# A change to a kernel

A Trainium2 kernel in Tile for eight cores. Each change is traced through the code before it is run; then its result is given, and at the end why.

## The inputs

From the reference program:

~~~python
kernel_name = 'mk_xattn_ffn_d1_seqx_r2_544798'
~~~

The reference program's inputs, by name, type and shape, before any split over the cores:

~~~text
x: bfloat16 [16, 256, 2048]
ctx_4096: bfloat16 [16, 256, 2048]
L0_xattn_Wq: bfloat16 [512, 256]
L0_xattn_Wk: bfloat16 [512, 256]
L0_xattn_Wv: bfloat16 [512, 256]
L0_xattn_Wo: bfloat16 [256, 512]
L0_xattn_bo: bfloat16 [256]
L0_xattn_g: bfloat16 [1, 256, 1]
L0_ffn_gate_w: bfloat16 [8, 2048]
L0_ffn_lora_A: bfloat16 [8, 64, 2048]
L0_ffn_lora_B: bfloat16 [8, 2048, 64]
~~~

## The kernel

This version passes the check below.

~~~python
from contextlib import ExitStack
import concourse.bass as bass
import concourse.tile as tile
from concourse import mybir
from concourse.kernels.custom_comms.operand import get_peer_info
from concourse.libnrt import ArmIdentity
ALU = mybir.AluOpType
ACTF = mybir.ActivationFunctionType
BF = mybir.dt.bfloat16
F32 = mybir.dt.float32
X = mybir.AxisListType.X
NODE = 128
CORES = ("core_a", "core_b", "hbm")
N = 2048
def input_shard_spec():
    return {
        "x": (CORES, None, None),
        "ctx_4096": (CORES, None, None),
        "L0_ffn_lora_A": (CORES, None, None),
        "L0_ffn_lora_B": (None, CORES, None),
    }
def _pa_by_logical():
    arms = [ArmIdentity(k, n=NODE) for k in range(NODE)]
    return {a.logical: a.pa for a in arms}
def kernel(tc, ins, outs):
    with ExitStack() as es:
        _kernel(es, tc, ins, outs)
def _kernel(es, tc, ins, outs):
    nc = tc.nc
    out = outs[0]
    groups = [list(range(8))]
    x_in, c_in = ins["x"], ins["ctx_4096"]
    es.enter_context(nc.allow_low_precision("bf16 compute"))
    pa_of = _pa_by_logical()
    cst = es.enter_context(tc.sbuf_pool(name="cst", bufs=1))
    wk = es.enter_context(tc.sbuf_pool(name="wk", bufs=1))
    psp = es.enter_context(tc.psum_pool(name="psp", bufs=1))
    dr = es.enter_context(tc.tile_pool(name="dr", bufs=1, space=bass.MemoryType.DRAM))
    V, T, G_, S_ = nc.vector, nc.tensor, nc.gpsimd, nc.scalar
    def psum(tag, bufs, shape=(128, 512), dt=F32):
        return psp.tile(list(shape), dt, tag=tag, name=tag, bufs=bufs)
    def big():
        return psum("ps", 5)
    def aux(shape, dt):
        return psum("aux", 1, shape, dt)
    S_.preload_act_table_set("natural_log_exp_and_others")
    st0 = wk.tile([128, 8192], BF, tag="E", name="st0", bufs=2)
    bt = [dict() for _ in range(2)]
    def load_w(k, name, rows):
        t = st0[:, k * 1024:(k + 1) * 1024].rearrange("p (t c) -> p t c", t=rows // 128)
        nc.sync.dma_start(out=t, in_=ins[name].rearrange("(t p) c -> p t c", p=128))
        return t
    def load_nat(d, key, src):
        t = wk.tile([128, 2, N], BF, tag="nat", name=key, bufs=2)
        for cc in range(2):
            nc.sync.dma_start(out=t[:, cc], in_=src[cc * 128:(cc + 1) * 128, :])
        d[key] = t
    def load_y(d, key, src):
        t = wk.tile([128, 8, 512], BF, tag="Y", name=key, bufs=2)
        for a in range(4):
            nc.sync.dma_start(
                out=t[32 * a:32 * a + 32],
                in_=src[:, a * 512:(a + 1) * 512].rearrange("(b i) n -> i b n", i=32),
            )
        d[key] = t
    wk_n = load_w(0, "L0_xattn_Wk", 512)
    load_nat(bt[0], "ctx", c_in[0])
    wq_n = load_w(1, "L0_xattn_Wq", 512)
    load_nat(bt[0], "x", x_in[0])
    load_y(bt[0], "cY", c_in[0])
    load_y(bt[0], "xY", x_in[0])
    wv_n = load_w(2, "L0_xattn_Wv", 512)
    wo_n = load_w(3, "L0_xattn_Wo", 256)
    a_sb = st0[0:64, 4096:6144]
    nc.sync.dma_start(out=a_sb, in_=ins["L0_ffn_lora_A"][0])
    b_sb = wk.tile([128, 2, 8, 64], BF, tag="MT", name="b_sb", bufs=2)
    for k in range(2):
        nc.sync.dma_start(out=b_sb[:, k], in_=ins["L0_ffn_lora_B"][:, k * 128:(k + 1) * 128, :].rearrange("e p r -> p e r"))
    g_sb = st0[0:8, 6144:8192]
    nc.sync.dma_start(out=g_sb, in_=ins["L0_ffn_gate_w"][:, :])
    borow = cst.tile([1, 256], BF, name="borow")
    nc.sync.dma_start(out=borow[:], in_=ins["L0_xattn_bo"].rearrange("(o c) -> o c", o=1))
    grow = cst.tile([1, 256], BF, name="grow")
    nc.sync.dma_start(out=grow[:], in_=ins["L0_xattn_g"].rearrange("a c b -> a (c b)"))
    identf = cst.tile([128, 128], F32, name="identf")
    G_.memset(identf[:], 1.0)
    G_.affine_select(
        out=identf[:], in_=identf[:], pattern=[[-1, 128]], compare_op=ALU.is_equal,
        fill=0.0, base=0, channel_multiplier=1,
    )
    ident = cst.tile([128, 128], BF, name="ident")
    V.tensor_copy(ident[:], identf[:])
    sel = cst.tile([128, 4, 128], BF, name="sel")
    G_.memset(sel[:], 0.0)
    for t in range(4):
        for hh in range(2):
            G_.memset(sel[64 * hh:64 * hh + 64, t].rearrange("p (k e) -> p k e", e=8)[:, :, 2 * t + hh], 1.0)
    onesr = cst.tile([1, 128], BF, name="onesr")
    G_.memset(onesr[:], 1.0)
    onesc = cst.tile([128, 1], BF, name="onesc")
    G_.memset(onesc[:], 1.0)
    ind0 = cst.tile([1, 128], BF, name="ind0")
    G_.memset(ind0[:], 0.0)
    G_.memset(ind0[:, 0:64], 1.0)
    mhalf = cst.tile([128, 16], F32, name="mhalf")
    G_.memset(mhalf[:], -0.5)
    iota8 = cst.tile([128, 8], F32, name="iota8")
    G_.iota(iota8[:], [[1, 8]], base=0, channel_multiplier=0, allow_small_or_imprecise_dtypes=True)
    ones128 = cst.tile([128, 128], BF, name="ones128")
    G_.memset(ones128[:], 1.0)
    bd = cst.tile([128, 4, 128], BF, name="bd")
    G_.memset(bd[:], 0.0)
    x1t = []
    for b in range(2):
        t = cst.tile([128, 16, 2, 144], BF, name=f"x1t{b}")
        x1t.append(t)
    def transp_w(src, nt, nc_, name):
        p = aux([128, nc_, nt * 128], BF)
        for cc in range(nc_):
            for t in range(nt):
                T.transpose(p[:, cc, t * 128:(t + 1) * 128], src[:, t, cc * 128:(cc + 1) * 128], ident[:])
        o = cst.tile([128, nc_, nt * 128], BF, name=name)
        V.tensor_copy(o[:], p[:])
        return o
    wkT = transp_w(wk_n, 4, 2, "wkT")
    env = {"wqT": transp_w(wq_n, 4, 2, "wqT")}
    def prep_q():
        p = aux([128, 4, 128], BF)
        for t in range(4):
            T.transpose(p[:, t, :], sel[:, t, :], ident[:])
        bsel = cst.tile([128, 4, 128], BF, name="bsel")
        V.tensor_scalar(out=bsel[:], in0=p[:], scalar1=0.25, scalar2=None, op0=ALU.mult)
        env["bsel"] = bsel
    def prep_vo():
        env["wvT"] = transp_w(wv_n, 4, 2, "wvT")
        env["woT"] = transp_w(wo_n, 2, 4, "woT")
        bo8 = cst.tile([1, 256], BF, name="bo8")
        V.tensor_scalar(out=bo8[:], in0=borow[:], scalar1=8.0, scalar2=None, op0=ALU.mult)
        env["bo8"] = bo8
        gbc = cst.tile([128, 256], BF, name="gbc")
        pg = aux([128, 256], F32)
        T.matmul(pg[:], lhsT=onesr[:], rhs=grow[:], start=True, stop=True)
        V.tensor_scalar(out=gbc[:], in0=pg[:], scalar1=16.0, scalar2=None, op0=ALU.mult)
        env["gbc"] = gbc
    AT = cst.tile([128, 8, 17, 64], BF, name="AT")
    BT = cst.tile([128, 8, 4, 256], BF, name="BT")
    def prep_ab():
        ag_p = wk.tile([128, 2, 16, 4, 32], BF, tag="xT", name="ag_p", bufs=1)
        a_p, g_p = ag_p[0:64, 0], ag_p[0:8, 1]
        at_loc = cst.tile([128, 17, 64], BF, name="at_loc")
        p = aux([128, 16, 64], BF)
        V.tensor_copy(a_p.rearrange("r m a j -> r a m j"), a_sb.rearrange("r (a m j) -> r a m j", a=4, j=32))
        for m in range(16):
            T.transpose(p[:, m, :], a_p[:, m].rearrange("r a j -> r (a j)"), ident[0:64, 0:64])
        G_.memset(at_loc[:, 16, :], 0.0)
        V.tensor_copy(at_loc[:, 0:16, :], p[:])
        p = aux([1, 64], F32)
        for m in range(16):
            T.matmul(p[:], lhsT=onesc[:], rhs=at_loc[:, m, :], start=m == 0, stop=m == 15)
        V.tensor_copy(at_loc[0:1, 16, :], p[:])
        b_loc = cst.tile([128, 4, 256], BF, name="b_loc")
        p = aux([128, 4, 256], BF)
        for k in range(2):
            for t in range(4):
                T.transpose(p[:, t, k * 128:(k + 1) * 128], b_sb[:, k, 2 * t:2 * t + 2, :].rearrange("p e r -> p (e r)"), ident[:])
        V.tensor_copy(b_loc[:], p[:])
        with tc.collective(replica_groups=groups, shared_outs=[AT[:], BT[:]], sems=1) as cc:
            (s0,) = cc.sems
            i1 = cc.remote_dma_broadcast_einops(
                AT[:].rearrange("p r m c -> p r (m c)"), at_loc[:].rearrange("p m c -> p (m c)"), remote_sem=s0, repeat="R p f -> S p R f")
            i2 = cc.remote_dma_broadcast_einops(
                BT[:].rearrange("p r t c -> p r (t c)"), b_loc[:].rearrange("p t c -> p (t c)"), remote_sem=s0, repeat="R p f -> S p R f")
            cc.wait_inc(s0, i1 + i2, acquire=[AT[:], BT[:]])
        gw = cst.tile([128, 16, 9], BF, name="gw")
        p = aux([128, 16, 8], BF)
        V.tensor_copy(g_p.rearrange("r m a j -> r a m j"), g_sb.rearrange("r (a m j) -> r a m j", a=4, j=32))
        for m in range(16):
            T.transpose(p[:, m, :], g_p[:, m].rearrange("r a j -> r (a j)"), ident[0:8, 0:8])
        G_.memset(gw[:], 1.0)
        V.tensor_copy(gw[:, :, 0:8], p[:])
        for b in range(2):
            for ct in range(2):
                G_.tensor_copy(x1t[b][:, :, ct, 128:137], gw[:])
        sgb = cst.tile([128, 8], F32, name="sgb")
        p = aux([128, 8], F32)
        for m in range(16):
            T.matmul(p[:], lhsT=ones128[:], rhs=gw[:, m, 0:8], start=m == 0, stop=m == 15)
        V.tensor_copy(sgb[:], p[:])
        env["sgb"] = sgb
    def prep_sab():
        sab = cst.tile([128, 512], F32, name="sab")
        p = aux([128, 512], F32)
        T.matmul(p[:].rearrange("p (e r) -> p e r", e=8), lhsT=onesr[:], rhs=AT[0:1, :, 16, :], start=True, stop=True)
        V.tensor_copy(sab[:], p[:])
        env["sab"] = sab
    def stage1(d, first):
        ctx, x = d["ctx"], d["x"]
        cv = wk.tile([128, 2, 16, 4, 32], BF, tag="cv", name="cv")
        for cc_ in range(2):
            for h in range(2):
                o = cv[:, cc_, 8 * h:8 * h + 8].rearrange("p m a j -> p a m j")
                i = ctx[:, cc_].rearrange("p (a m j) -> p a m j", a=4, j=32)[:, :, 8 * h:8 * h + 8]
                if first and h == 1:
                    S_.activation(out=o, in_=i, func=ACTF.Copy)
                else:
                    V.tensor_copy(o, i)
        ek = wk.tile([128, 16, 512], BF, tag="E", name="ek", bufs=2)
        for m in range(16):
            p = big()
            for cc_ in range(2):
                T.matmul(p[:], lhsT=cv[:, cc_, m].rearrange("p a j -> p (a j)"), rhs=wkT[:, cc_, :], start=cc_ == 0, stop=cc_ == 1)
            S_.activation(out=ek[:, m, :], in_=p[:], func=ACTF.Exp)
            if m == 3:
                mv = wk.tile([128, 2, 2], F32, tag="mv", name="mv", bufs=2)
                for cc_ in range(2):
                    st = wk.tile([128, 4, 6], F32, tag="st", name="st", bufs=2)
                    for k in range(4):
                        V.bn_stats(st[:, k, :], x[:, cc_, k * 512:(k + 1) * 512])
                    V.bn_aggr(mv[:, cc_, :], st[:])
                rs = wk.tile([128, 2], F32, tag="rs", name="rs", bufs=2)
                V.tensor_scalar(out=rs[:], in0=mv[:, :, 1], scalar1=1e-5, scalar2=None, op0=ALU.add)
                G_.tensor_tensor(out=rs[:], in0=rs[:], in1=mhalf[:, 0:2], op=ALU.pow)
                mu2 = wk.tile([128, 2, 2], BF, tag="mu2", name="mu2", bufs=2)
                V.tensor_scalar(out=mu2[:, :, 0], in0=mv[:, :, 0], scalar1=-1.0, scalar2=None, op0=ALU.mult)
                V.scalar_tensor_tensor(out=mu2[:, :, 1], in0=mv[:, :, 0], scalar=-1.0, in1=mu2[:, :, 0], op0=ALU.mult, op1=ALU.subtract)
                wqs = wk.tile([128, 2, 512], BF, tag="wqs", name="wqs", bufs=2)
                for cc_ in range(2):
                    V.tensor_scalar(out=wqs[:, cc_, :], in0=env["wqT"][:, cc_, :], scalar1=rs[:, cc_:cc_ + 1], scalar2=None, op0=ALU.mult)
                cT = wk.tile([128, 16, 258], BF, tag="cT", name="cT")
                G_.memset(cT[:, :, 256:258], 1.0)
                for h in range(2):
                    V.transpose(
                        out=cT[:, 8 * h:8 * h + 8, 0:256].rearrange("p m (b i) -> p b m i", i=32),
                        in_=d["cY"][:, :, 256 * h:256 * h + 256].rearrange("p b (m j) -> p b m j", j=32),
                    )
            yield 2
        pb = aux([128, 4, 2], F32)
        for t in range(4):
            for cc_ in range(2):
                T.matmul(pb[:, t, :], lhsT=wqs[:, cc_, t * 128:(t + 1) * 128], rhs=mu2[:, cc_, :], start=cc_ == 0, stop=cc_ == 1)
        bq = wk.tile([128, 4], F32, tag="bq", name="bq", bufs=2)
        V.tensor_reduce(out=bq[:], in_=pb[:], axis=X, op=ALU.add)
        e = wk.tile([128, 4, 16, 4, 32], BF, tag="E", name="e", bufs=2)
        for a in range(4):
            for t in range(4):
                p = big()
                for cc_ in range(2):
                    T.matmul(p[:], lhsT=wqs[:, cc_, t * 128:(t + 1) * 128], rhs=x[:, cc_, a * 512:(a + 1) * 512], start=cc_ == 0, stop=cc_ == 1)
                S_.activation(out=e[:, t, :, a, :], in_=p[:].rearrange("p (m j) -> p m j", j=32), func=ACTF.Exp, bias=bq[:, t:t + 1])
                if first and (a, t) == (0, 3):
                    prep_q()
                    prep_vo()
                if first and (a, t) == (1, 3):
                    prep_ab()
                yield 2
        pS = psum("pG", 1)
        for t in range(4):
            for a in range(4):
                T.matmul(pS[32 * a:32 * a + 32, :], lhsT=sel[:, t, 0:32], rhs=e[:, t, :, a, :], start=t == 0, stop=t == 3)
        l = wk.tile([128, 512], F32, tag="l", name="l")
        S_.activation(out=l[:], in_=pS[:], func=ACTF.Ln)
        r = wk.tile([128, 512], BF, tag="r", name="r")
        S_.activation(out=r[:], in_=l[:], func=ACTF.Exp, scale=-1.0)
        yield 4
        GT = wk.tile([128, 2, 512], BF, tag="GT", name="GT")
        rz = wk.tile([128, 4], F32, tag="rz", name="rz", bufs=2)
        for t in range(4):
            p = big()
            for m in range(16):
                T.matmul(p[:, 0:257], lhsT=ek[:, m, t * 128:(t + 1) * 128], rhs=cT[:, m, 0:257], start=m == 0, stop=m == 15)
                if m % 4 == 3:
                    yield 2
            V.reciprocal(rz[:, t:t + 1], p[:, 256:257])
            gs = wk.tile([128, 256], BF, tag="gs", name="gs", bufs=2)
            V.tensor_scalar(out=gs[:], in0=p[:, 0:256], scalar1=rz[:, t:t + 1], scalar2=None, op0=ALU.mult)
            p2 = aux([128, 2, 128], BF)
            for cc_ in range(2):
                T.transpose(p2[:, cc_, :], gs[:, cc_ * 128:(cc_ + 1) * 128], ident[:])
            V.tensor_copy(GT[:, :, t * 128:(t + 1) * 128], p2[:])
            pr = [big() for _ in range(4)]
            for a in range(4):
                T.matmul(pr[a][:], lhsT=env["bsel"][32 * a:32 * a + 32, t, :], rhs=r[32 * a:32 * a + 32, :], start=True, stop=True)
            for a in range(4):
                V.tensor_tensor(out=e[:, t, :, a, :], in0=e[:, t, :, a, :], in1=pr[a][:].rearrange("p (m j) -> p m j", j=32), op=ALU.mult)
            yield 1
        d["e"] = e
        p = aux([128, 4, 128], F32)
        for t in range(4):
            for cc_ in range(2):
                T.matmul(p[:, t, :], lhsT=env["wvT"][:, cc_, t * 128:(t + 1) * 128], rhs=GT[:, cc_, t * 128:(t + 1) * 128], start=cc_ == 0, stop=cc_ == 1)
        V.tensor_copy(bd[0:64, :, 0:64], p[0:64, :, 0:64])
        V.tensor_copy(bd[64:128, :, 64:128], p[64:128, :, 64:128])
        MT = wk.tile([128, 4, 256], BF, tag="MT", name="MT", bufs=2)
        for h in range(2):
            p = aux([128, 2, 256], F32)
            for k in range(2):
                t = 2 * h + k
                T.matmul(p[:, k, :], lhsT=bd[:, t, :], rhs=env["woT"][:, t, :], start=True, stop=t != 0)
                if t == 0:
                    T.matmul(p[:, k, :], lhsT=ind0[:], rhs=env["bo8"][:], start=False, stop=True)
            V.tensor_scalar(out=MT[:, 2 * h:2 * h + 2, :], in0=p[:], scalar1=0.125, scalar2=None, op0=ALU.mult)
        d["MT"] = MT
        yield 3
    land0 = dr.tile([2, 2, 8, 128, 1024], BF, name="land0")
    def open_landing(b):
        if b == 0:
            slots = [[[land0[ct, h, r] for r in range(1, 8)] for h in range(2)] for ct in range(2)]
            whole = [land0[:]]
        else:
            tiles = [wk.tile([128, 8, 1024], BF, tag="E", name=f"lE{k}", bufs=2) for k in range(2)]
            tiles += [wk.tile([128, 4, 1024], BF, tag="nat", name=f"lN{k}", bufs=2) for k in range(2)]
            tiles.append(wk.tile([128, 4, 1024], BF, tag="cv", name="lC"))
            flat = [t[:, k] for t in tiles for k in range(t.shape[1])]
            slots = [[flat[14 * ct + 7 * h:14 * ct + 7 * h + 7] for h in range(2)] for ct in range(2)]
            whole = [t[:] for t in tiles]
        es2 = ExitStack()
        tcc = es2.enter_context(tc.collective(replica_groups=groups, shared_outs=whole, sems=4, alternate_barrier_sems=True))
        return es2, tcc, slots
    out_v = out.rearrange("(r b) c (a h n) -> b h r c a n", b=2, a=4, h=2)
    def stage2(b):
        d = bt[b]
        e, MT, x1 = d["e"], d["MT"], x1t[b]
        xT = wk.tile([128, 16, 256], BF, tag="xT", name="xT", bufs=1)
        for h in range(4):
            V.transpose(
                out=xT[:, 4 * h:4 * h + 4].rearrange("p m (b i) -> p b m i", i=32),
                in_=d["xY"][:, :, 128 * h:128 * h + 128].rearrange("p b (m j) -> p b m j", j=32),
            )
        acc = [None, None]
        def a_mm(ct, m):
            if m == 0:
                acc[ct] = (psum("pA", 1), psum("pG", 1))
            pA, pG = acc[ct]
            T.matmul(pG[:, 0:137], lhsT=x1[:, m, ct, 0:128], rhs=x1[:, m, ct, 0:137], start=m == 0, stop=m == 15)
            T.matmul(pA[:], lhsT=x1[:, m, ct, 0:128], rhs=AT[:, :, m, :], start=m == 0, stop=m == 15)
        LAG = 3
        for k in range(8 + LAG):
            if k < 8:
                p = big()
                for h in range(2):
                    for t in range(4):
                        T.matmul(p[:, h * 256:(h + 1) * 256], lhsT=e[:, t, 2 * k + h].rearrange("p a j -> p (a j)"), rhs=MT[:, t, :], start=t == 0, stop=t == 3)
                ss = wk.tile([128, 2], F32, tag="ss", name="ss", bufs=4)
                for h in range(2):
                    junk = wk.tile([128, 256], BF, tag="junk", name="junk", bufs=2)
                    S_.activation(out=junk[:], in_=p[:, h * 256:(h + 1) * 256], func=ACTF.Square, accum_out=ss[:, h:h + 1])
                V.tensor_scalar(out=ss[:], in0=ss[:], scalar1=1e-24, scalar2=None, op0=ALU.max)
                G_.tensor_tensor(out=ss[:], in0=ss[:], in1=mhalf[:, 0:2], op=ALU.pow)
                tt = wk.tile([128, 2, 256], BF, tag="tt", name="tt", bufs=3)
                for h in range(2):
                    V.scalar_tensor_tensor(out=tt[:, h, :], in0=p[:, h * 256:(h + 1) * 256], scalar=ss[:, h:h + 1], in1=env["gbc"][:], op0=ALU.mult, op1=ALU.mult)
                V.tensor_tensor(out=x1[:, 2 * k:2 * k + 2, :, 0:128], in0=tt[:].rearrange("p h (c q) -> p h c q", c=2),
                                in1=xT[:, 2 * k:2 * k + 2, :].rearrange("p h (c q) -> p h c q", c=2), op=ALU.add)
                yield 4
            if k >= LAG:
                for h in range(2):
                    a_mm(0, 2 * (k - LAG) + h)
                yield 2.6
        if b == 0:
            prep_sab()
        gate = [None, None]
        def gating(ct):
            pA, pG = acc[ct]
            sgb, sab = env["sgb"], env["sab"]
            sm = wk.tile([128, 64], F32, tag="sm", name="sm", bufs=2)
            nm, var, rstd = sm[:, 0:1], sm[:, 1:2], sm[:, 2:3]
            V.tensor_scalar(out=nm, in0=pG[:, 136:137], scalar1=-1.0 / N, scalar2=None, op0=ALU.mult)
            hc = wk.tile([128, 512], BF, tag="hc", name="hc", bufs=1)
            V.scalar_tensor_tensor(out=hc[:], in0=sab[:], scalar=nm, in1=pA[:], op0=ALU.mult, op1=ALU.add)
            dg = wk.tile([128, 128], BF, tag="dg", name="dg", bufs=1)
            V.scalar_tensor_tensor(out=dg[:], in0=pG[:, 0:128], scalar=1.0 / N, in1=identf[:], op0=ALU.mult, op1=ALU.mult, accum_out=var)
            lg = sm[:, 8:16]
            V.scalar_tensor_tensor(out=lg, in0=sgb[:], scalar=nm, in1=pG[:, 128:136], op0=ALU.mult, op1=ALU.add)
            V.tensor_tensor(out=sm[:, 3:4], in0=nm, in1=nm, op=ALU.mult)
            V.tensor_tensor(out=var, in0=var, in1=sm[:, 3:4], op=ALU.subtract)
            V.tensor_scalar(out=var, in0=var, scalar1=0.0, scalar2=1e-5, op0=ALU.max, op1=ALU.add)
            S_.activation(out=rstd, in_=var, func=ACTF.Ln)
            S_.activation(out=rstd, in_=rstd, func=ACTF.Exp, scale=-0.5)
            mx = sm[:, 16:24]
            V.max(out=mx, in_=lg)
            ix = wk.tile([128, 8], mybir.dt.uint32, tag="ix", name="ix", bufs=2)
            V.max_index(out=ix[:], in_max=mx, in_values=lg)
            ixf = sm[:, 24:32]
            V.tensor_copy(ixf, ix[:])
            V.tensor_tensor(out=sm[:, 4:5], in0=mx[:, 1:2], in1=mx[:, 0:1], op=ALU.subtract)
            S_.activation(out=sm[:, 4:5], in_=sm[:, 4:5], func=ACTF.Exp, scale=rstd)
            V.tensor_scalar(out=sm[:, 5:6], in0=sm[:, 4:5], scalar1=1.0, scalar2=None, op0=ALU.add)
            V.reciprocal(sm[:, 5:6], sm[:, 5:6])
            V.tensor_tensor(out=sm[:, 5:6], in0=sm[:, 5:6], in1=rstd, op=ALU.mult)
            V.tensor_tensor(out=sm[:, 6:7], in0=sm[:, 5:6], in1=sm[:, 4:5], op=ALU.mult)
            w = sm[:, 32:40]
            V.tensor_scalar(out=w, in0=iota8[:], scalar1=ixf[:, 0:1], scalar2=sm[:, 5:6], op0=ALU.is_equal, op1=ALU.mult)
            V.tensor_scalar(out=sm[:, 40:48], in0=iota8[:], scalar1=ixf[:, 1:2], scalar2=sm[:, 6:7], op0=ALU.is_equal, op1=ALU.mult)
            V.tensor_tensor(out=w, in0=w, in1=sm[:, 40:48], op=ALU.add)
            hw = wk.tile([128, 512], BF, tag="hw", name="hw", bufs=2)
            V.tensor_tensor(out=hw[:].rearrange("p (e r) -> p e r", e=8), in0=hc[:].rearrange("p (e r) -> p e r", e=8),
                            in1=w.unsqueeze(2).broadcast_to([128, 8, 64]), op=ALU.mult)
            gate[ct] = hw
        gating(0)
        es2, tcc, slots = open_landing(b)
        for m in range(16 if b == 0 else 8):
            a_mm(1, m)
            yield 1.3
        if b == 0:
            gating(1)
        bv = BT[:].rearrange("p (a h) t (m j) -> p a h t m j", h=2, j=32)
        for ct in range(2):
            hw = gate[ct]
            pT = aux([128, 4, 128], BF)
            for t in range(4):
                T.transpose(pT[:, t, :], hw[:, t * 128:(t + 1) * 128], ident[:])
            hT = wk.tile([128, 4, 128], BF, tag="hT", name="hT", bufs=2)
            V.tensor_copy(hT[:], pT[:])
            cs = slice(ct * 128, (ct + 1) * 128)
            for g in range(4):
                h = g // 2
                if g % 2 == 0:
                    ot = wk.tile([128, 4, 256], BF, tag="ot", name="ot", bufs=6)
                p = big()
                for k in range(4):
                    T.matmul(p[:, k * 128:(k + 1) * 128], lhsT=x1[:, 4 * g + k, ct, 0:128], rhs=ident[:], start=k == 0, stop=False, skip_group_check=True)
                for t in range(4):
                    rhs = bv[:, :, h, t, (g % 2) * 4:(g % 2) * 4 + 4, :].rearrange("p a m j -> p m a j")
                    T.matmul(p[:], lhsT=hT[:, t, :], rhs=rhs, start=False, stop=t == 3, skip_group_check=True)
                q = (g % 2) * 128
                S_.activation(out=ot[:, :, q:q + 128].rearrange("p a (m j) -> p m a j", j=32),
                              in_=p[:].rearrange("p (m a j) -> p m a j", m=4, j=32), func=ACTF.Copy)
                if g % 2 == 1:
                    nc.sync.dma_start(out=out_v[b, h][0, cs], in_=ot[:])
                    sl = slots[ct][h]
                    send(tcc, tcc.sems[2 * ct + h], sl, ot)
                    for r_ in range(7):
                        nc.sync.dma_start(out=out_v[b, h][1 + r_, cs], in_=sl[r_].rearrange("p (a n) -> p a n", a=4), cond=is0)
                yield 5
            if b == 1 and ct == 0:
                for m in range(8, 16):
                    a_mm(1, m)
                gating(1)
        es2.close()
    def send(tcc, sem, slots, ot):
        for arm in tc.SwitchCoreId([mybir.EngineType.Pool], n=NODE):
            rank = arm.logical % 8
            if rank == 0:
                tcc.wait_entry_barrier(synchronizes=[])
                tcc.wait_inc(sem, 3 * 16 + 4 * 8, acquire=slots)
                continue
            peer = get_peer_info(arm.pa, pa_of[arm.logical - rank])
            tcc.remote_dma(slots[rank - 1], ot[:].rearrange("p a n -> p (a n)"), remote_sem=sem, pid=peer.peer_pid,
                           routing_id=peer.peer_routing_id, dma_engine_mask=peer.peer_dma_mask)
    def run(*gens):
        live = [[0.0, tot, g] for g, tot in gens]
        while live:
            it = min(live, key=lambda s: s[0] / s[1])
            try:
                it[0] += next(it[2])
            except StopIteration:
                live.remove(it)
    pid = nc.sync.partition_id()
    is0 = nc.sync.snap(pid == 0)
    s1 = stage1(bt[0], True)
    for _ in s1:
        pass
    load_nat(bt[1], "ctx", c_in[1])
    load_nat(bt[1], "x", x_in[1])
    load_y(bt[1], "cY", c_in[1])
    load_y(bt[1], "xY", x_in[1])
    run((stage2(0), 32 + 21 + 21 + 40), (stage1(bt[1], False), 104))
    run((stage2(1), 1))
~~~

## The check

Each version is built for the chip and then run in the instruction-level simulator with its race detector on. The run must end, and the outputs must be finite and agree with the reference within bounds. A version can fail by a data race, a semaphore race, a deadlock, NaN or inf, wrong values, a read of memory that it has not written, or a refusal by the build. The simulator fills memory that was never written with NaN and refuses most reads of bytes that still belong to an earlier tile. Tile gives a tile its slot at its first write; tiles of one tag take their slots in the order in which the code first writes them, while other ready work may be reordered; a deadlock over slots is found when the kernel is built. The race detector takes semaphore waits and drains, with what follows from them, as order. Queue order serves between TensorE's matmuls and transposes, except in the row-tile case below; on another engine it does not order a compute instruction's write after an earlier compute instruction's read, whatever the distance. It also counts as data races, when nothing orders them, two engines on one PSUM bank and 32-partition quadrant, reads included; two matmuls from different row tiles of one tiling mode into one bank and quadrant; and two Pool instructions in which different Q7 cores both read or both write the same 16 partitions, the cores being counted from each operand's start partition. A wait on an engine's compute instruction covers its earlier compute instructions. Most reads of SBUF or PSUM bytes last written under another tensor's name are refused, padding included.

## Change 1, to the kernel above

~~~diff
--- before.py
+++ after.py
@@ -1,4 +1,5 @@
 from contextlib import ExitStack
+from itertools import chain
 import concourse.bass as bass
 import concourse.tile as tile
 from concourse import mybir
@@ -66,8 +67,8 @@
     wk_n = load_w(0, "L0_xattn_Wk", 512)
     load_nat(bt[0], "ctx", c_in[0])
     wq_n = load_w(1, "L0_xattn_Wq", 512)
+    load_y(bt[0], "cY", c_in[0])
     load_nat(bt[0], "x", x_in[0])
-    load_y(bt[0], "cY", c_in[0])
     load_y(bt[0], "xY", x_in[0])
     wv_n = load_w(2, "L0_xattn_Wv", 512)
     wo_n = load_w(3, "L0_xattn_Wo", 256)
@@ -205,12 +206,22 @@
                 else:
                     V.tensor_copy(o, i)
         ek = wk.tile([128, 16, 512], BF, tag="E", name="ek", bufs=2)
+        cT = wk.tile([128, 16, 258], BF, tag="cT", name="cT")
+        G_.memset(cT[:, :, 256:258], 1.0)
+        def cT_part(h):
+            V.transpose(
+                out=cT[:, 4 * h:4 * h + 4, 0:256].rearrange("p m (b i) -> p b m i", i=32),
+                in_=d["cY"][:, :, 128 * h:128 * h + 128].rearrange("p b (m j) -> p b m j", j=32),
+            )
         for m in range(16):
             p = big()
             for cc_ in range(2):
                 T.matmul(p[:], lhsT=cv[:, cc_, m].rearrange("p a j -> p (a j)"), rhs=wkT[:, cc_, :], start=cc_ == 0, stop=cc_ == 1)
             S_.activation(out=ek[:, m, :], in_=p[:], func=ACTF.Exp)
-            if m == 3:
+            if m == 0 and first:
+                for h in range(4):
+                    cT_part(h)
+            if m == 1:
                 mv = wk.tile([128, 2, 2], F32, tag="mv", name="mv", bufs=2)
                 for cc_ in range(2):
                     st = wk.tile([128, 4, 6], F32, tag="st", name="st", bufs=2)
@@ -226,13 +237,10 @@
                 wqs = wk.tile([128, 2, 512], BF, tag="wqs", name="wqs", bufs=2)
                 for cc_ in range(2):
                     V.tensor_scalar(out=wqs[:, cc_, :], in0=env["wqT"][:, cc_, :], scalar1=rs[:, cc_:cc_ + 1], scalar2=None, op0=ALU.mult)
-                cT = wk.tile([128, 16, 258], BF, tag="cT", name="cT")
-                G_.memset(cT[:, :, 256:258], 1.0)
-                for h in range(2):
-                    V.transpose(
-                        out=cT[:, 8 * h:8 * h + 8, 0:256].rearrange("p m (b i) -> p b m i", i=32),
-                        in_=d["cY"][:, :, 256 * h:256 * h + 256].rearrange("p b (m j) -> p b m j", j=32),
-                    )
+            if not first and m % 4 == 3:
+                cT_part(m // 4)
+            if first and m == 13:
+                prep_vo()
             yield 2
         pb = aux([128, 4, 2], F32)
         for t in range(4):
@@ -241,19 +249,18 @@
         bq = wk.tile([128, 4], F32, tag="bq", name="bq", bufs=2)
         V.tensor_reduce(out=bq[:], in_=pb[:], axis=X, op=ALU.add)
         e = wk.tile([128, 4, 16, 4, 32], BF, tag="E", name="e", bufs=2)
+        d["e"] = e
         for a in range(4):
             for t in range(4):
                 p = big()
                 for cc_ in range(2):
                     T.matmul(p[:], lhsT=wqs[:, cc_, t * 128:(t + 1) * 128], rhs=x[:, cc_, a * 512:(a + 1) * 512], start=cc_ == 0, stop=cc_ == 1)
                 S_.activation(out=e[:, t, :, a, :], in_=p[:].rearrange("p (m j) -> p m j", j=32), func=ACTF.Exp, bias=bq[:, t:t + 1])
-                if first and (a, t) == (0, 3):
+                if first and (a, t) == (1, 3):
                     prep_q()
-                    prep_vo()
-                if first and (a, t) == (1, 3):
                     prep_ab()
                 yield 2
-        pS = psum("pG", 1)
+        pS = big()
         for t in range(4):
             for a in range(4):
                 T.matmul(pS[32 * a:32 * a + 32, :], lhsT=sel[:, t, 0:32], rhs=e[:, t, :, a, :], start=t == 0, stop=t == 3)
@@ -264,7 +271,7 @@
         yield 4
         GT = wk.tile([128, 2, 512], BF, tag="GT", name="GT")
         rz = wk.tile([128, 4], F32, tag="rz", name="rz", bufs=2)
-        for t in range(4):
+        def g_mm(t):
             p = big()
             for m in range(16):
                 T.matmul(p[:, 0:257], lhsT=ek[:, m, t * 128:(t + 1) * 128], rhs=cT[:, m, 0:257], start=m == 0, stop=m == 15)
@@ -272,24 +279,40 @@
                     yield 2
             V.reciprocal(rz[:, t:t + 1], p[:, 256:257])
             gs = wk.tile([128, 256], BF, tag="gs", name="gs", bufs=2)
-            V.tensor_scalar(out=gs[:], in0=p[:, 0:256], scalar1=rz[:, t:t + 1], scalar2=None, op0=ALU.mult)
+            S_.activation(out=gs[:], in_=p[:, 0:256], func=ACTF.Copy, scale=rz[:, t:t + 1])
+            d["gs"] = gs
+        def g_tr(t):
+            gs = d["gs"]
             p2 = aux([128, 2, 128], BF)
             for cc_ in range(2):
                 T.transpose(p2[:, cc_, :], gs[:, cc_ * 128:(cc_ + 1) * 128], ident[:])
-            V.tensor_copy(GT[:, :, t * 128:(t + 1) * 128], p2[:])
+            S_.activation(out=GT[:, :, t * 128:(t + 1) * 128], in_=p2[:], func=ACTF.Copy)
+        def bcast(t):
             pr = [big() for _ in range(4)]
             for a in range(4):
                 T.matmul(pr[a][:], lhsT=env["bsel"][32 * a:32 * a + 32, t, :], rhs=r[32 * a:32 * a + 32, :], start=True, stop=True)
             for a in range(4):
-                V.tensor_tensor(out=e[:, t, :, a, :], in0=e[:, t, :, a, :], in1=pr[a][:].rearrange("p (m j) -> p m j", j=32), op=ALU.mult)
-            yield 1
-        d["e"] = e
+                ev = e[:, t, :, a, :]
+                if a % 2 == 0:
+                    V.tensor_tensor(out=ev, in0=ev, in1=pr[a][:].rearrange("p (m j) -> p m j", j=32), op=ALU.mult)
+                else:
+                    rb = wk.tile([128, 16, 32], BF, tag="rb", name="rb", bufs=2)
+                    S_.activation(out=rb[:].rearrange("p m j -> p (m j)"), in_=pr[a][:], func=ACTF.Copy)
+                    V.tensor_tensor(out=ev, in0=ev, in1=rb[:], op=ALU.mult)
+        yield from g_mm(0)
+        for t in range(1, 4):
+            bcast(t - 1)
+            g_tr(t - 1)
+            yield 1.5
+            yield from g_mm(t)
+        g_tr(3)
         p = aux([128, 4, 128], F32)
         for t in range(4):
             for cc_ in range(2):
                 T.matmul(p[:, t, :], lhsT=env["wvT"][:, cc_, t * 128:(t + 1) * 128], rhs=GT[:, cc_, t * 128:(t + 1) * 128], start=cc_ == 0, stop=cc_ == 1)
-        V.tensor_copy(bd[0:64, :, 0:64], p[0:64, :, 0:64])
-        V.tensor_copy(bd[64:128, :, 64:128], p[64:128, :, 64:128])
+        S_.activation(out=bd[0:64, :, 0:64], in_=p[0:64, :, 0:64], func=ACTF.Copy)
+        S_.activation(out=bd[64:128, :, 64:128], in_=p[64:128, :, 64:128], func=ACTF.Copy)
+        bcast(3)
         MT = wk.tile([128, 4, 256], BF, tag="MT", name="MT", bufs=2)
         for h in range(2):
             p = aux([128, 2, 256], F32)
@@ -298,7 +321,7 @@
                 T.matmul(p[:, k, :], lhsT=bd[:, t, :], rhs=env["woT"][:, t, :], start=True, stop=t != 0)
                 if t == 0:
                     T.matmul(p[:, k, :], lhsT=ind0[:], rhs=env["bo8"][:], start=False, stop=True)
-            V.tensor_scalar(out=MT[:, 2 * h:2 * h + 2, :], in0=p[:], scalar1=0.125, scalar2=None, op0=ALU.mult)
+            S_.activation(out=MT[:, 2 * h:2 * h + 2, :], in_=p[:], func=ACTF.Copy, scale=0.125)
         d["MT"] = MT
         yield 3
     land0 = dr.tile([2, 2, 8, 128, 1024], BF, name="land0")
@@ -326,13 +349,16 @@
                 out=xT[:, 4 * h:4 * h + 4].rearrange("p m (b i) -> p b m i", i=32),
                 in_=d["xY"][:, :, 128 * h:128 * h + 128].rearrange("p b (m j) -> p b m j", j=32),
             )
-        acc = [None, None]
+        accG = psum("pG", 1)
+        accA = [None, None]
+        def g_mm(m):
+            for ct in range(2):
+                T.matmul(accG[:, ct * 137:ct * 137 + 137], lhsT=x1[:, m, ct, 0:128], rhs=x1[:, m, ct, 0:137],
+                         start=m == 0 and ct == 0, stop=m == 15, skip_group_check=True)
         def a_mm(ct, m):
             if m == 0:
-                acc[ct] = (psum("pA", 1), psum("pG", 1))
-            pA, pG = acc[ct]
-            T.matmul(pG[:, 0:137], lhsT=x1[:, m, ct, 0:128], rhs=x1[:, m, ct, 0:137], start=m == 0, stop=m == 15)
-            T.matmul(pA[:], lhsT=x1[:, m, ct, 0:128], rhs=AT[:, :, m, :], start=m == 0, stop=m == 15)
+                accA[ct] = psum("pA", 1)
+            T.matmul(accA[ct][:], lhsT=x1[:, m, ct, 0:128], rhs=AT[:, :, m, :], start=m == 0, stop=m == 15)
         LAG = 3
         for k in range(8 + LAG):
             if k < 8:
@@ -354,58 +380,66 @@
                 yield 4
             if k >= LAG:
                 for h in range(2):
-                    a_mm(0, 2 * (k - LAG) + h)
-                yield 2.6
+                    m = 2 * (k - LAG) + h
+                    g_mm(m)
+                    a_mm(0, m)
+                yield 3.2
         if b == 0:
             prep_sab()
-        gate = [None, None]
-        def gating(ct):
-            pA, pG = acc[ct]
-            sgb, sab = env["sgb"], env["sab"]
-            sm = wk.tile([128, 64], F32, tag="sm", name="sm", bufs=2)
-            nm, var, rstd = sm[:, 0:1], sm[:, 1:2], sm[:, 2:3]
-            V.tensor_scalar(out=nm, in0=pG[:, 136:137], scalar1=-1.0 / N, scalar2=None, op0=ALU.mult)
-            hc = wk.tile([128, 512], BF, tag="hc", name="hc", bufs=1)
-            V.scalar_tensor_tensor(out=hc[:], in0=sab[:], scalar=nm, in1=pA[:], op0=ALU.mult, op1=ALU.add)
-            dg = wk.tile([128, 128], BF, tag="dg", name="dg", bufs=1)
-            V.scalar_tensor_tensor(out=dg[:], in0=pG[:, 0:128], scalar=1.0 / N, in1=identf[:], op0=ALU.mult, op1=ALU.mult, accum_out=var)
-            lg = sm[:, 8:16]
-            V.scalar_tensor_tensor(out=lg, in0=sgb[:], scalar=nm, in1=pG[:, 128:136], op0=ALU.mult, op1=ALU.add)
-            V.tensor_tensor(out=sm[:, 3:4], in0=nm, in1=nm, op=ALU.mult)
-            V.tensor_tensor(out=var, in0=var, in1=sm[:, 3:4], op=ALU.subtract)
+        def gate_w():
+            sgb = env["sgb"]
+            gv = accG[:, 0:274].rearrange("p (c k) -> p c k", c=2)
+            sm = wk.tile([128, 2, 64], F32, tag="sm", name="sm", bufs=2)
+            nm, var, rstd = sm[:, :, 0], sm[:, :, 1], sm[:, :, 2]
+            V.tensor_scalar(out=nm, in0=gv[:, :, 136], scalar1=-1.0 / N, scalar2=None, op0=ALU.mult)
+            dg = wk.tile([128, 128], BF, tag="dg", name="dg", bufs=2)
+            for ct in range(2):
+                V.scalar_tensor_tensor(out=dg[:], in0=gv[:, ct, 0:128], scalar=1.0 / N, in1=identf[:], op0=ALU.mult, op1=ALU.mult, accum_out=sm[:, ct, 1:2])
+            V.tensor_tensor(out=sm[:, :, 3], in0=nm, in1=nm, op=ALU.mult)
+            V.tensor_tensor(out=var, in0=var, in1=sm[:, :, 3], op=ALU.subtract)
             V.tensor_scalar(out=var, in0=var, scalar1=0.0, scalar2=1e-5, op0=ALU.max, op1=ALU.add)
             S_.activation(out=rstd, in_=var, func=ACTF.Ln)
             S_.activation(out=rstd, in_=rstd, func=ACTF.Exp, scale=-0.5)
-            mx = sm[:, 16:24]
-            V.max(out=mx, in_=lg)
-            ix = wk.tile([128, 8], mybir.dt.uint32, tag="ix", name="ix", bufs=2)
-            V.max_index(out=ix[:], in_max=mx, in_values=lg)
-            ixf = sm[:, 24:32]
-            V.tensor_copy(ixf, ix[:])
-            V.tensor_tensor(out=sm[:, 4:5], in0=mx[:, 1:2], in1=mx[:, 0:1], op=ALU.subtract)
-            S_.activation(out=sm[:, 4:5], in_=sm[:, 4:5], func=ACTF.Exp, scale=rstd)
-            V.tensor_scalar(out=sm[:, 5:6], in0=sm[:, 4:5], scalar1=1.0, scalar2=None, op0=ALU.add)
-            V.reciprocal(sm[:, 5:6], sm[:, 5:6])
-            V.tensor_tensor(out=sm[:, 5:6], in0=sm[:, 5:6], in1=rstd, op=ALU.mult)
-            V.tensor_tensor(out=sm[:, 6:7], in0=sm[:, 5:6], in1=sm[:, 4:5], op=ALU.mult)
-            w = sm[:, 32:40]
-            V.tensor_scalar(out=w, in0=iota8[:], scalar1=ixf[:, 0:1], scalar2=sm[:, 5:6], op0=ALU.is_equal, op1=ALU.mult)
-            V.tensor_scalar(out=sm[:, 40:48], in0=iota8[:], scalar1=ixf[:, 1:2], scalar2=sm[:, 6:7], op0=ALU.is_equal, op1=ALU.mult)
-            V.tensor_tensor(out=w, in0=w, in1=sm[:, 40:48], op=ALU.add)
+            ix = wk.tile([128, 2, 8], mybir.dt.uint32, tag="ix", name="ix", bufs=2)
+            for ct in range(2):
+                V.scalar_tensor_tensor(out=sm[:, ct, 8:16], in0=sgb[:], scalar=sm[:, ct, 0:1], in1=gv[:, ct, 128:136], op0=ALU.mult, op1=ALU.add)
+            for ct in range(2):
+                V.max(out=sm[:, ct, 16:24], in_=sm[:, ct, 8:16])
+            V.tensor_tensor(out=sm[:, :, 4], in0=sm[:, :, 17], in1=sm[:, :, 16], op=ALU.subtract)
+            for ct in range(2):
+                V.max_index(out=ix[:, ct, :], in_max=sm[:, ct, 16:24], in_values=sm[:, ct, 8:16])
+            V.tensor_copy(sm[:, :, 24:32], ix[:])
+            V.tensor_tensor(out=sm[:, :, 4], in0=sm[:, :, 4], in1=rstd, op=ALU.mult)
+            S_.activation(out=sm[:, :, 4], in_=sm[:, :, 4], func=ACTF.Exp)
+            V.tensor_scalar(out=sm[:, :, 5], in0=sm[:, :, 4], scalar1=1.0, scalar2=None, op0=ALU.add)
+            V.reciprocal(sm[:, :, 5], sm[:, :, 5])
+            V.tensor_tensor(out=sm[:, :, 5], in0=sm[:, :, 5], in1=rstd, op=ALU.mult)
+            V.tensor_tensor(out=sm[:, :, 6], in0=sm[:, :, 5], in1=sm[:, :, 4], op=ALU.mult)
+            for ct in range(2):
+                V.tensor_scalar(out=sm[:, ct, 32:40], in0=iota8[:], scalar1=sm[:, ct, 24:25], scalar2=sm[:, ct, 5:6], op0=ALU.is_equal, op1=ALU.mult)
+                V.tensor_scalar(out=sm[:, ct, 40:48], in0=iota8[:], scalar1=sm[:, ct, 25:26], scalar2=sm[:, ct, 6:7], op0=ALU.is_equal, op1=ALU.mult)
+            V.tensor_tensor(out=sm[:, :, 32:40], in0=sm[:, :, 32:40], in1=sm[:, :, 40:48], op=ALU.add)
+            return sm
+        hcs = [None, None]
+        def hc_of(ct, sm):
+            hc = wk.tile([128, 512], BF, tag="hc", name="hc", bufs=2)
+            V.scalar_tensor_tensor(out=hc[:], in0=env["sab"][:], scalar=sm[:, ct, 0:1], in1=accA[ct][:], op0=ALU.mult, op1=ALU.add)
             hw = wk.tile([128, 512], BF, tag="hw", name="hw", bufs=2)
             V.tensor_tensor(out=hw[:].rearrange("p (e r) -> p e r", e=8), in0=hc[:].rearrange("p (e r) -> p e r", e=8),
-                            in1=w.unsqueeze(2).broadcast_to([128, 8, 64]), op=ALU.mult)
-            gate[ct] = hw
-        gating(0)
+                            in1=sm[:, ct, 32:40].unsqueeze(2).broadcast_to([128, 8, 64]), op=ALU.mult)
+            hcs[ct] = hw
+        sm = gate_w()
+        hc_of(0, sm)
+        SPLIT = 16 if b == 0 else 10
+        for m in range(SPLIT):
+            a_mm(1, m)
+            yield 1
+        if b == 0:
+            hc_of(1, sm)
         es2, tcc, slots = open_landing(b)
-        for m in range(16 if b == 0 else 8):
-            a_mm(1, m)
-            yield 1.3
-        if b == 0:
-            gating(1)
         bv = BT[:].rearrange("p (a h) t (m j) -> p a h t m j", h=2, j=32)
         for ct in range(2):
-            hw = gate[ct]
+            hw = hcs[ct]
             pT = aux([128, 4, 128], BF)
             for t in range(4):
                 T.transpose(pT[:, t, :], hw[:, t * 128:(t + 1) * 128], ident[:])
@@ -433,9 +467,9 @@
                         nc.sync.dma_start(out=out_v[b, h][1 + r_, cs], in_=sl[r_].rearrange("p (a n) -> p a n", a=4), cond=is0)
                 yield 5
             if b == 1 and ct == 0:
-                for m in range(8, 16):
+                for m in range(SPLIT, 16):
                     a_mm(1, m)
-                gating(1)
+                hc_of(1, sm)
         es2.close()
     def send(tcc, sem, slots, ot):
         for arm in tc.SwitchCoreId([mybir.EngineType.Pool], n=NODE):
@@ -464,5 +498,4 @@
     load_nat(bt[1], "x", x_in[1])
     load_y(bt[1], "cY", c_in[1])
     load_y(bt[1], "xY", x_in[1])
-    run((stage2(0), 32 + 21 + 21 + 40), (stage1(bt[1], False), 104))
-    run((stage2(1), 1))
+    run((stage2(0), 126), (chain(stage1(bt[1], False), stage2(1)), 160))
~~~

### Trace

1. Hunks in order.
 - Import of `chain`; `cY` loads move ahead of `x` loads (tags `Y`, `nat`).
 - `cT` is made and memset before the `ek` loop. Its transposes become four parts (all at m=0 for batch 0, at m=3,7,11,15 for batch 1). The statistics move to m==1 and `prep_vo` to m==13 (tag `aux`, reads of `st0`).
 - `d["e"]` is set early, `prep_q` moves to (1,3), and `pS` moves from tag `pG` to `ps`.
 - The G phase splits into `g_mm`, `g_tr` and `bcast`; several copies go to ScalarE, with new tag `rb`.
 - `bd` and `MT` are written by ScalarE.
 - Stage 2 gets one `accG` for both ct, and `pA` is allotted separately. `gate_w` and `hc_of` replace `gating`; `hc`, `dg` and `sm` grow.
 - `SPLIT` is 16 or 10, and the landing opens later.
 - The scheduling becomes `run((stage2(0), 126), (chain(stage1(bt[1], False), stage2(1)), 160))`.

2. cT parts. Part h writes `cT[:, 4 * h:4 * h + 4, 0:256]` from `cY[:, :, 128h:128h+128]`: both views are [128, 8, 4, 32]. For h=0 the m are 0-3, for h=3 they are 12-15, so all 16 are covered. The Pool memset takes columns 256:258, which are disjoint. Every read by `cT[:, m, 0:257]` has a writer for both batches, since `m // 4` yields 0,1,2,3.

3. `prep_vo` at m==13. It reads `wv_n` and `wo_n` in `st0`, takes `aux` three times and writes `wvT`, `woT`, `gbc`. Its users come later. `pb` follows in `aux` and needs only `wqs` and `mu2`. No cycle.

4. Tag `E`, bufs=2, batch 0. First writes are `st0`, `ek0`, `e0`. `e0` needs `st0` released, while `prep_ab` reads `a_sb` and `g_sb` from `st0` only at (1,3), after eight `ps` tiles in code order. Could that lock? `prep_ab` uses `aux` and `xT`, never `ps`, and reads nothing of `e0`. Its copies can be scheduled while the exps wait, after which `st0` is free. That closes on those operands.

5. Tag `E`, batch 1. `ek1` takes the slot of `ek0`, whose last reads are `g_mm` of batch 0, all before `run`. `e1` is fifth and needs `e0` or `ek1` released. `ek1` is read by batch 1's `g_mm`, whose `ps` tiles come after all those of `e1`. `e0` is read by stage2(0): `lhsT=e[:, t, 2 * k + h]` for k=0..7, each into `p = big()`. So `e1`'s first exp waits for stage2(0) at k=7, and k=7 needs a `ps` slot. Question: how many `e1` tiles of tag `ps` stand before those p in code order?

6. `run` by hand: it advances the generator with the least done/total.
 - stage2(0) yields 4 for each k<8 and 3.2 from k=3 on. Segment starts: k=0 at 0, k=1 at 4, k=2 at 8, k=3 at 12, k=4 at 19.2, k=5 at 26.4, k=6 at 33.6, k=7 at 40.8. Divided by 126: k=5 at 0.2095, k=6 at 0.2667, k=7 at 0.3238.
 - stage1 of batch 1: `ek` trip m starts at 2m. The 16 trips total 32, so `e1` tile j starts at 32+2j. Divided by 160: j=0 at 0.2000, j=1 at 0.2125, j=4 at 0.2500, j=5 at 0.2625, j=6 at 0.2750, j=9 at 0.3125, j=10 at 0.3250.
 - Code order is therefore: e1 j=0, stage2 k=5, e1 j=1 to 5, stage2 k=6, e1 j=6 to 9, stage2 k=7. The `a_mm` segments in between use `pA` and `pG`, not `ps`.

7. Slots. `big()` is `psum("ps", 5)`. Tile j holds its bank until `S_.activation(out=e[:, t, :, a, :], in_=p[:]...Exp...)` reads it, and that exp writes `e1`, which has no slot. The p of k=5 is freed by its own Square and `scalar_tensor_tensor`, which do not need `e1`. Tiles j=0..4 then hold all five banks. Tile j=5 is next in the tag and needs a sixth bank; k=6's p stands behind it. First writes of one tag keep code order, so k=6 cannot pass j=5, and no free bank would remain for it anyway. The cycle is: e1 exp → release of `e0` → k=6, k=7 matmuls → a `ps` bank → an e1 exp.

8. Could reordering break it? Running stage2's matmuls first would need k=6's p to be first written before j=5 at least, against code order. Even with TensorE free to take other ready work, the remaining work cannot release `E`: `g_mm` for `ek1` also needs `ps` banks behind j=15. The old totals, 114 and 104, gave e1 j=0 at 0.3077, j=1 at 0.3269, j=2 at 0.3462 and k=7 at 38.4/114 = 0.3368. Only two tiles waited there, with three banks left; this agrees with the constant 5 in the passing kernel.

9. `accG`. ct=0 at m=0 has start and ct=1 does not. Columns 0:137 and 137:274 lie in one bank (1096 of 2048 bytes). The Trainium skill's PSUM page says the first `first_mm` clears the bank's bits and a later group on disjoint columns overwrites where they are clear. TensorE starts and completes matmuls in order, so ct=1's first product is an overwrite. Sound.

10. `pS` in `ps` is four quadrants of one bank, each with its own start; `l` frees it. ScalarE reads PSUM and writes bf16 to SBUF for `gs`, `GT`, `bd`, `MT` and `rb`, and a per-partition scale operand is allowed on that engine. `rb` is written by ScalarE before VectorE reads it.

11. stage2(1) starts when stage1 ends, at 107.5/160 = 0.672, where stage2(0) is near 84.7. By then `gate_w` (57.6) and `hc_of(1)` (73.6) have read `pG` and `pA`. The second landing opens near 175/160, after stage2(0) closes at 113.6/126. No added cycle there.

12. Space: about 72 KiB in `cst` and 129 KiB in `wk`, some 7 KiB below the roughly 208 KiB usable.

13. Weighing. The one fault found is the cycle of steps 5 to 7. It follows from code order and slot counts alone, so it holds on every schedule, and it should be met when the kernel is built, before any value or race. The forecast is a deadlock over the `ps` and `E` slots.

Verdict before the run: it deadlocks (chance of passing: 4 in 100).

### Result

The version deadlocked.

~~~text
concourse.bass_interp.DeadlockException: Deadlock detected!
Tile xT_1573 (needed by I-1574, InstStreamTranspose from kernel.py::348) is waiting for a slot of tag 'xT' (without tag= or offset=, a tile's tag is its name) of pool 'wk' (bufs=1); all of that tag's slots are held by xT_725.
Tile e_953 (needed by I-957, InstActivation from kernel.py::258) is waiting for a slot of tag 'E' of pool 'wk' (bufs=2); all of that tag's slots are held by e_332, ek_756.
Tile ps_1000 (needed by I-1001, InstMatmult from kernel.py::257) is waiting for a slot of tag 'ps' (without tag= or offset=, a tile's tag is its name) of pool 'psp' (bufs=5); all of that tag's slots are held by ps_954, ps_978, ps_982, ps_986, ps_996.
Tile pA_1188 (needed by I-1189, InstMatmult from kernel.py::361) is waiting for a slot of tag 'pA' (without tag= or offset=, a tile's tag is its name) of pool 'psp' (bufs=1); all of that tag's slots are held by pA_889.
If the tiles on a line above must be live at the same time, raise bufs= for their tag or give some of them another tag.
Core 0, ins I-1002, InstMatmult from kernel.py::257 deadlocked waiting for instruction I-1001, InstMatmult from kernel.py::257 to start in instruction I-1002
Core 0, ins I-1003, InstActivation from kernel.py::258 deadlocked waiting for instruction I-1002, InstMatmult from kernel.py::257 to complete in instruction I-1003
Core 0, ins I-1005, InstMatmult from kernel.py::368 deadlocked waiting for instruction I-1001, InstMatmult from kernel.py::257 to start in instruction I-1005
Core 0, ins I-1006, InstMatmult from kernel.py::368 deadlocked waiting for instruction I-1001, InstMatmult from kernel.py::257 to start in instruction I-1006
Core 0, ins I-1006, InstMatmult from kernel.py::368 deadlocked waiting for instruction I-1005, InstMatmult from kernel.py::368 to start in instruction I-1006
[cut]
~~~

## Trying a fix

Steps 5 to 7 found it: e_953 waits for a slot held by e_332, and ps_1000 is tile j=5 behind five full ps banks. A repair must put k=7 ahead of the fifth e1 tile; weighting the ek trips does so and keeps the chained overlap.

~~~diff
--- before.py
+++ after.py
@@ -242,5 +242,5 @@
             if first and m == 13:
                 prep_vo()
-            yield 2
+            yield 3
         pb = aux([128, 4, 2], F32)
         for t in range(4):
~~~

Tile j now starts at (48+2j)/160: 0.3000, 0.3125, 0.3250. Stage2 k=7 starts at 40.8/126 = 0.3238, so two tiles stand before it and three banks stay free. Stage1 ends at 123.5/160, still before stage2(0) ends, and the second landing opens after the first collective closes. Space and tile counts are unchanged. The risk left is a value or race fault hidden so far in the new gating or copies. Chance of passing: 84 in 100.

The patched version passed the check.

The run confirms that the changed trip weight removes the lock, and the chain runs to its end; the patched version was not run on a chip. It cures the fault and keeps the change, giving up part of the interleaving: stage2(1) starts at 123.5/160 = 0.772, not 0.672. "A repair must put k=7 ahead" is too strong: a free slot for batch 1's `e` would also break the cycle, though a third `E` slot of 16 KiB does not fit in the space left. The total 160 is another place to mend.

## Why change 1 failed

The check's statement that tiles of one tag are first written in code order, together with `bufs`, decides the case. The kernel before the change has the same slot counts for `E` and `ps`, but its totals 114 and 104 let only two `ps` tiles of batch 1's `e` stand before k=7, so three banks stayed free for stage2(0) to finish its reads of `e`. With 126 and 160, six of them stand before k=6, one more than `ps` has banks.

On a chip. The build stops while the instructions are being ordered, so no program exists and nothing reaches a chip.

The trace in hindsight. The forecast of the trace was right, by the right cause. Steps 5 to 7 decided it. Step 8's order under the old totals (0.3077, 0.3269, then 0.3368 for k=7) also recounts.

Step 12's "129 KiB in `wk`" is slightly high: the tiles add up to about 128.3 KiB, with `cst` at 72, so the margin is about 7.6 KiB. Its conclusion that the tiles fit stands.

The first result bears out step 4: batch 0's `e_332` did get its slot. The code of steps 9 and 10 stays in the patched version, which passed. So does the chained start of step 11, with moved numbers: stage1 of batch 1 now ends at 123.5/160, where stage2(0) is near 97.3, still after its reads of `pG` and `pA` and before the second landing opens.

To carry over. When a change alters the code order of work that shares a slot tag, here through the weights or totals that interleave two generators, list the tiles of that tag in code order. Count how many wait for a slot of a full second tag and stand before the last reader that would free that slot. If that reader needs a tile of the first tag too, they must number fewer than its `bufs`.
